# Mamba layers, normalisation, bilinear rotations, Fourier attention and FP8 feed-forward

A Trainium2 kernel in Tile, and a series of changes to it. Each change is traced through the code, then its result is given.

The kernel runs four stages in turn: `_mamba`, `_norms_and_pool`, `_bilinear` and `_tokens`, each opening its own pools and passing results through DRAM scratch, the statistics tiles or the feature tiles. In `_mamba` the sequence is cut into 8 chunks of 512 columns, and each unit is one chunk, one layer and one pair of batches. The generator `front` computes normalisation, convolution, projections and step sizes of the next unit, while `back` runs the state scan of the current one; the two alternate at each `yield`. TensorE broadcasts and reduces through PSUM, ScalarE applies activations and copies, VectorE runs the scans, and GpSimd forms the low parts and the products with C. Tile derives every semaphore from tile accesses, and the PSUM pools of `_mamba` (1 + 4 + 2 + 1 banks) fill all eight banks, so tag `mm` has a single slot.

## The inputs

The reference program's inputs, by name, type and shape:

~~~text
x: float32 [4, 96, 64, 64]
L0_conv_ln_g: float32 [2, 96]
L0_conv_ln_b: float32 [2, 96]
L0_conv_in_w: float32 [2, 96, 384]
L0_conv_conv_w: float32 [2, 192, 4]
L0_conv_conv_b: float32 [2, 192]
L0_conv_xproj_w: float32 [2, 192, 38]
L0_conv_dt_w: float32 [2, 6, 192]
L0_conv_dt_b: float32 [2, 192]
L0_conv_A_log: float32 [2, 192, 16]
L0_conv_Dp: float32 [2, 192]
L0_conv_out_w: float32 [2, 192, 96]
L0_conv_gp_w: float32 [96, 96]
L0_conv_gp_b: float32 [96]
L0_conv_fus_w: float32 [96, 192]
L0_conv_fus_b: float32 [96]
L0_conv_bn_g: float32 [96]
L0_conv_bn_b: float32 [96]
L1_conv_weight: float32 [96, 96, 96]
L1_conv_bias: float32 [96]
L1_conv_mask: float32 [96, 96, 96]
L2_attn_w1: float32 [192, 96]
L2_attn_bn1_gamma: float32 [192]
L2_attn_bn1_beta: float32 [192]
L2_attn_bn1_mean: float32 [192]
L2_attn_bn1_var: float32 [192]
L2_attn_r: float32 [192, 192]
L2_attn_i: float32 [192, 192]
L2_attn_rb: float32 [192]
L2_attn_ib: float32 [192]
L2_attn_w2: float32 [96, 192]
L2_attn_bn2_gamma: float32 [96]
L2_attn_bn2_beta: float32 [96]
L2_attn_bn2_mean: float32 [96]
L2_attn_bn2_var: float32 [96]
L2_ffn_W1: float32 [384, 96]
L2_ffn_b1: float32 [384]
L2_ffn_W2: float32 [96, 384]
L2_ffn_b2: float32 [96]
L3_attn_w1: float32 [192, 96]
L3_attn_bn1_gamma: float32 [192]
L3_attn_bn1_beta: float32 [192]
L3_attn_bn1_mean: float32 [192]
L3_attn_bn1_var: float32 [192]
L3_attn_r: float32 [192, 192]
L3_attn_i: float32 [192, 192]
L3_attn_rb: float32 [192]
L3_attn_ib: float32 [192]
L3_attn_w2: float32 [96, 192]
L3_attn_bn2_gamma: float32 [96]
L3_attn_bn2_beta: float32 [96]
L3_attn_bn2_mean: float32 [96]
L3_attn_bn2_var: float32 [96]
L3_ffn_W1: float32 [384, 96]
L3_ffn_b1: float32 [384]
L3_ffn_W2: float32 [96, 384]
L3_ffn_b2: float32 [96]
~~~

## The kernel

This version passes the check below.

~~~python
import math
from contextlib import ExitStack
import concourse.bass as bass
import concourse.tile as tile
from concourse import mybir
from concourse.masks import make_identity
from concourse._compat import with_exitstack
F32 = mybir.dt.float32
F32R = mybir.dt.float32r
I32 = mybir.dt.int32
F16 = mybir.dt.float16
BF16 = mybir.dt.bfloat16
F8 = mybir.dt.float8e5
AF = mybir.ActivationFunctionType
ALU = mybir.AluOpType
AX = mybir.AxisListType
PSUM = bass.MemoryType.PSUM
DRAM = bass.MemoryType.DRAM
B, C, L = 4, 96, 4096
HW = 64
NL = 2
DS = 16
DIN = 192
DTR = 6
TC = 512
NCH = L // TC
H = 192
NI, NJ = 128, 32
HID = 384
NHC = HID // 128
EPS = 1e-5
NROT = C // 2 + 1
CW = 1024
_V_LNG, _V_LNB = 0, 2
_V_GPB, _V_FUSB, _V_BNG, _V_BNB, _V_L1B = 4, 5, 6, 7, 8
_V_ATT = 9
_NV = _V_ATT + 2 * 8
def _load(nc, pool, src, shape, name, dtype=F32):
    t = pool.tile(shape, dtype, name=name, tag=name)
    nc.sync.dma_start(t, src)
    return t
def _mamba(ctx, tc, io, w, fd, fstats, xstats):
    nc = tc.nc
    wp = ctx.enter_context(tc.tile_pool(name="mw", bufs=1))
    work = ctx.enter_context(tc.tile_pool(name="mwork", bufs=2))
    scan = ctx.enter_context(tc.tile_pool(name="mscan", bufs=2))
    ps_mm = ctx.enter_context(tc.tile_pool(name="mps", bufs=1, space=PSUM))
    ps_dl = ctx.enter_context(tc.tile_pool(name="mpsdl", bufs=2, space=PSUM))
    ps_du = ctx.enter_context(tc.tile_pool(name="mpsdu", bufs=1, space=PSUM))
    ps_y = ctx.enter_context(tc.tile_pool(name="mpsy", bufs=1, space=PSUM))
    vec, ident = w["vec"], w["ident"]
    def stage(name, shape, tag, at, size):
        n = math.prod(shape[1:])
        t = scan.tile([128, size, TC], F32, name=name, tag=tag).rearrange("p a m -> p (a m)")[: shape[0], at : at + n]
        return t.rearrange("p (a m) -> p a m", a=shape[1]) if len(shape) == 3 else t
    def staged(src, name, *where):
        t = stage(name, *where)
        nc.sync.dma_start(t, src)
        return t
    pv = _load(nc, wp, io["pvec"], [128, NL * 6], "pvec")
    a_log = staged(io["a_log"], "a_log", [128, NL * 24], "dbx", 0, 2)
    xp = _load(nc, wp, io["xp"].rearrange("l h c m -> c l h m"), [128, NL, 2, DTR + 256], "xp")
    dt_w = _load(nc, wp, io["dt_w"].rearrange("l r d -> r l d"), [64, NL, 256], "dt_w")
    out_w = _load(nc, wp, io["out_w"].rearrange("l h c m -> c l h m"), [128, NL, 2, C], "out_w")
    fus_w = _load(nc, wp, io["fus_wT"][0:C, :], [C, C], "fus_w")
    selF = staged(io["k_sel"].rearrange("c (j m) -> c j m", j=4), "selF", [128, 4, 128], "dbx", 0, 2)
    red = _load(nc, wp, io["k_red"].rearrange("c (j m) -> c j m", j=4), [128, 4, 32], "red")
    ctr = _load(nc, wp, io["k_center"], [C, C], "ctr")
    mean1 = wp.tile([C, 1], F32, name="mean1", tag="mean1")
    nc.gpsimd.memset(mean1, 1.0 / C)
    sel = wp.tile([128, 4, 128], F32R, name="sel", tag="sel")
    nc.vector.tensor_copy(sel, selF)
    aneg = wp.tile([128, NL * 24], F32, name="aneg", tag="aneg")
    nc.scalar.activation(aneg, a_log, AF.Exp)
    nc.vector.tensor_scalar(aneg, aneg, -1.0, None, ALU.mult)
    wk, wz = [], []
    for l in range(NL):
        iw = staged(io["in_w"][l], f"iw{l}", [C, 2 * DIN], "hs", 0, 4)
        cw = staged(io["conv_w"][l], f"cw{l}", [C + 1, 4, DIN], "hc", 0, 4)
        p_b = ps_mm.tile([128, TC], F32, name=f"p_b{l}", tag="mm")
        nc.tensor.matmul(p_b[C : C + 1, 0 : 2 * DIN], vec[:, _V_LNB + l : _V_LNB + l + 1], iw, start=True, stop=True)
        ig = stage(f"ig{l}", [C + 1, 2 * DIN], "dbx", 0, 2)
        nc.vector.tensor_scalar(ig[:C], iw, vec[:, _V_LNG + l : _V_LNG + l + 1], None, ALU.mult)
        nc.scalar.copy(ig[C:], p_b[C : C + 1, 0 : 2 * DIN])
        t = wp.tile([C + 1, 4, DIN], F32, name=f"wk{l}", tag=f"wk{l}")
        nc.vector.tensor_tensor(t, cw, ig[:, None, 0:DIN].to_broadcast([C + 1, 4, DIN]), ALU.mult)
        wk.append(t)
        t = wp.tile([C + 1, DIN], F32, name=f"wz{l}", tag=f"wz{l}")
        nc.vector.tensor_copy(t, ig[:, DIN:])
        wz.append(t)
    hst, hn_buf, dtb = {}, {}, {}
    for l in range(NL):
        for pr in range(2):
            hst[pr, l] = wp.tile([128, 48], F32, name=f"hst{pr}_{l}", tag=f"hst{pr}_{l}")
            nc.gpsimd.memset(hst[pr, l], 0.0)
        for b in range(B):
            hn_buf[b, l] = wp.tile([C + 1, 3 + TC], F32, name=f"hn{b}_{l}", tag=f"hn{b}_{l}")
            nc.gpsimd.memset(hn_buf[b, l][:, 0:3], 0.0)
            nc.gpsimd.memset(hn_buf[b, l][C:, 3:], 1.0)
    for n in range(2):
        dtb[n] = wp.tile([64, TC], F32, name=f"dt{n}", tag=f"dt{n}")
        nc.gpsimd.memset(dtb[n], 0.0)
    def col(l, n, k):
        at = l * 6 + n * 2 + (k == 2)
        return pv[:, at : at + 1]
    def mm(u, shape=None):
        return ps_mm.tile(shape or [128, TC], F32, name=f"mm_{u}", tag="mm")
    def front(unit, s_in, got):
        ch, l, pr = unit
        u = f"{ch}_{l}_{pr}"
        bs = (2 * pr, 2 * pr + 1)
        def tl(tag, shape=None, dtype=F32, bufs=None):
            kw = {} if bufs is None else {"bufs": bufs}
            return work.tile(shape or [128, TC], dtype, name=f"{tag}_{u}", tag=tag, **kw)
        xc = {}
        for n, b in enumerate(bs):
            p = mm(f"xc{n}{u}", [C, TC])
            nc.tensor.matmul(p, ctr, s_in[b], start=True, stop=True)
            xc[b] = tl(f"xc{n}", [C, TC], bufs=1)
            nc.scalar.copy(xc[b], p)
            yield
        p_v = mm(f"v{u}", [128, 8])
        sqs = []
        for n, b in enumerate(bs):
            sq = tl("sq", [C, TC])
            nc.scalar.activation(sq, xc[b], AF.Square)
            sqs.append(sq)
        for n in range(2):
            for j in range(4):
                nc.tensor.matmul(
                    p_v[:, n * 4 + j : n * 4 + j + 1], sqs[n][:, j * 128 : (j + 1) * 128], mean1, start=True, stop=True
                )
        yield
        ve = tl("ve", [128, 8])
        nc.vector.tensor_scalar(ve, p_v, EPS, None, ALU.add)
        r = tl("r", [128, 8])
        it = tl("it", [128, 8], I32)
        nc.vector.tensor_single_scalar(it, ve.bitcast(I32), 1, op=ALU.logical_shift_right)
        nc.vector.tensor_scalar(r.bitcast(I32), it, -1.0, float(0x5F3759DF), ALU.mult, ALU.add)
        a = tl("ra", [128, 8])
        nc.vector.tensor_scalar(ve, ve, -0.5, None, ALU.mult)
        for _ in range(4):
            nc.vector.tensor_tensor(a, r, r, ALU.mult)
            nc.vector.tensor_tensor(a, a, ve, ALU.mult)
            nc.vector.scalar_tensor_tensor(r, a, 1.5, r, ALU.add, ALU.mult)
        yield
        for n, b in enumerate(bs):
            p = mm(f"r{n}{u}", [C, TC])
            for j in range(4):
                nc.tensor.matmul(
                    p[:, j * 128 : (j + 1) * 128],
                    r[:, n * 4 + j : n * 4 + j + 1].to_broadcast([128, C]),
                    ident,
                    start=True,
                    stop=True,
                )
            hn = hn_buf[b, l]
            if ch:
                nc.scalar.copy(hn[:, 0:3], hn[:, TC:])
            nc.vector.tensor_tensor(hn[:C, 3:], p, xc[b], ALU.mult)
            yield
        def per_tile(weights, k, taps):
            p = mm(f"pt{k}{u}{len(taps)}")
            for i, (t, off) in enumerate(taps):
                fl = dict(start=(i == 0), stop=(i == len(taps) - 1))
                cols = slice(off, off + TC)
                if k < 2:
                    nc.tensor.matmul(p, weights[l][:, t, 0:128] if t is not None else weights[l][:, 0:128], hn_buf[bs[k], l][:, cols], **fl)
                else:
                    for n in range(2):
                        wt = weights[l][:, t, 128:DIN] if t is not None else weights[l][:, 128:DIN]
                        nc.tensor.matmul(p[64 * n : 64 * n + 64], wt, hn_buf[bs[n], l][:, cols], **fl)
            return p
        xcv, zs = [], []
        for k in range(3):
            p = per_tile(wk, k, [(t, t) for t in range(4)])
            t = tl(f"xcv{k}")
            nc.scalar.activation(t, p, AF.Silu, bias=col(l, 0, k))
            xcv.append(t)
            yield
        for k in range(3):
            p = per_tile(wz, k, [(None, 3)])
            t = tl(f"zs{k}")
            nc.scalar.activation(t, p, AF.Silu)
            zs.append(t)
            yield
        def proj(p, n, c0, c1):
            nc.tensor.matmul(p, xp[:, l, 0, c0:c1], xcv[n], start=True, stop=False)
            rows = slice(64 * n, 64 * n + 64)
            nc.tensor.matmul(p, xp[rows, l, 1, c0:c1], xcv[2][rows], start=False, stop=True)
        dt = dtb[pr]
        p = mm(f"dt{u}")
        for n in range(2):
            proj(p[32 * n : 32 * n + DTR], n, 0, DTR)
        for n in range(2):
            nc.scalar.copy(dt[32 * n : 32 * n + DTR], p[32 * n : 32 * n + DTR])
        yield
        bc = []
        for n in range(2):
            for c0, nm in ((DTR, "bb"), (DTR + 128, "cc")):
                p = mm(f"{nm}{n}{u}")
                proj(p, n, c0, c0 + 128)
                t = tl(f"{nm}{n}")
                nc.scalar.copy(t, p)
                bc.append(t)
                yield
        bb, cc = bc[0::2], bc[1::2]
        parts = []
        for k in range(3):
            p = mm(f"d{k}{u}")
            if k < 2:
                nc.tensor.matmul(p, dt_w[32 * k : 32 * k + DTR, l, 0:128], dt[32 * k : 32 * k + DTR], start=True, stop=True)
            else:
                nc.tensor.matmul(p, dt_w[:, l, 128:256], dt, start=True, stop=True)
            dl = tl("dl", bufs=1)
            _softplus(nc, tl, dl, p, col(l, 1, k))
            dh = tl("dh", dtype=F32R, bufs=4)
            nc.scalar.copy(dh, dl)
            yield
            du = tl("du")
            nc.vector.tensor_tensor(du, dl, xcv[k], ALU.mult)
            uh = tl("uh", dtype=F32R, bufs=4)
            nc.scalar.copy(uh, du)
            lo = tl("dlo", dtype=F32R, bufs=4)
            nc.gpsimd.tensor_tensor(lo, dl, dh.bitcast(F32), ALU.subtract)
            ul = tl("ulo", dtype=F32R, bufs=4)
            nc.gpsimd.tensor_tensor(ul, du, uh.bitcast(F32), ALU.subtract)
            parts.append((dh, lo, uh, ul))
            yield
        got.append((s_in, xcv, zs, bb, cc, parts))
    def back(unit, s_in, xcv, zs, bb, cc, parts):
        ch, l, pr = unit
        u = f"{ch}_{l}_{pr}"
        bs = (2 * pr, 2 * pr + 1)
        ys = []
        for k in range(3):
            dh, dlo, uh, ulo = parts[k]
            p_y = ps_y.tile([128, TC], F32, name=f"py_{u}_{k}", tag="py")
            for r in range(4):
                hs = scan.tile([128, 4, TC], F32, name=f"hs_{u}_{k}_{r}", tag="hs")
                for i0 in (0, 2):
                    p_dl = ps_dl.tile([128, 2, TC], F32, name=f"pdl_{u}_{k}_{r}_{i0}", tag="pdl")
                    p_du = ps_du.tile([128, 2, TC], F32, name=f"pdu_{u}_{k}_{r}_{i0}", tag="pdu")
                    for p, hi, lo in ((p_dl, dh, dlo), (p_du, uh, ulo)):
                        for src, first in ((hi, True), (lo, False)):
                            for i in (0, 1):
                                rows = slice(32 * (i0 + i), 32 * (i0 + i) + 32)
                                nc.tensor.matmul(p[:, i, :], sel[rows, r, :], src[rows], start=first, stop=not first)
                    dbx = scan.tile([128, 2, TC], F32, name=f"dbx_{u}_{k}_{r}_{i0}", tag="dbx")
                    bsrc = bb[k] if k < 2 else bb[i0 // 2]
                    nc.vector.tensor_tensor(dbx, p_du, bsrc[:, None, :].to_broadcast([128, 2, TC]), ALU.mult)
                    for i in (0, 1):
                        g = 4 * (i0 + i) + r
                        ga = l * 24 + (g if k < 2 else 16 + g % 8)
                        nc.scalar.activation(p_dl[:, i, :], p_dl[:, i, :], AF.Exp, scale=aneg[:, ga : ga + 1])
                        st = k * 16 + r * 4 + i0 + i
                        nc.vector.tensor_tensor_scan(
                            hs[:, i0 + i, :], p_dl[:, i, :], dbx[:, i, :], hst[pr, l][:, st : st + 1], ALU.mult, ALU.add
                        )
                    yield
                st = k * 16 + r * 4
                nc.scalar.copy(hst[pr, l][:, st : st + 4], hs[:, :, TC - 1])
                hc = scan.tile([128, 4, TC], F32, name=f"hc_{u}_{k}_{r}", tag="hc")
                for i0 in (0, 2):
                    csrc = cc[k] if k < 2 else cc[i0 // 2]
                    sl = slice(i0, i0 + 2)
                    nc.gpsimd.tensor_tensor(hc[:, sl, :], hs[:, sl, :], csrc[:, None, :].to_broadcast([128, 2, TC]), ALU.mult)
                for i in range(4):
                    nc.tensor.matmul(
                        p_y[32 * i : 32 * i + 32], red[:, r, :], hc[:, i, :], start=(r == 0), stop=(r == 3)
                    )
            y = work.tile([128, TC], F32, name=f"y{k}_{u}", tag=f"y{k}", bufs=1)
            nc.vector.scalar_tensor_tensor(y, xcv[k], col(l, 2, k), p_y, ALU.mult, ALU.add)
            nc.vector.tensor_tensor(y, y, zs[k], ALU.mult)
            ys.append(y)
        for n, b in enumerate(bs):
            p = mm(f"o{n}{u}", [C, TC])
            nc.tensor.matmul(p, out_w[:, l, 0, :], ys[n], start=True, stop=False)
            rows = slice(64 * n, 64 * n + 64)
            nc.tensor.matmul(p, out_w[rows, l, 1, :], ys[2][rows], start=False, stop=True)
            s = work.tile([C, TC], F32, name=f"s_{u}_{n}", tag=f"s{l}_{b if l == 0 else n}", bufs=1)
            nc.vector.tensor_tensor(s, p, s_in[b], ALU.add)
            yield
            if l + 1 < NL:
                seq[b, ch, l + 1] = s
            else:
                cols = slice(ch * TC, (ch + 1) * TC)
                p_f = mm(f"f{n}{u}", [C, TC])
                nc.tensor.matmul(p_f, fus_w, s, start=True, stop=True)
                ft = work.tile([C, TC], F32, name=f"ft_{u}_{n}", tag="ft", bufs=1)
                nc.scalar.copy(ft, p_f)
                nc.sync.dma_start(fd[b][:, cols], ft)
                nc.vector.bn_stats(fstats[:, b, ch, :], ft)
                yield
    def load(ch):
        for b in range(B):
            xt = work.tile([C, TC], F32, name=f"x_{b}_{ch}", tag=f"x{b}", bufs=1)
            nc.sync.dma_start(xt, io["x"][b, :, ch * TC : (ch + 1) * TC])
            nc.vector.bn_stats(xstats[:, b, ch, :], xt)
            seq[b, ch, 0] = xt
    seq = {}
    units = [(ch, l, pr) for ch in range(NCH) for l in range(NL) for pr in range(2)]
    def begin(unit, got):
        ch, l, pr = unit
        if l == 0 and pr == 0:
            load(ch)
        return front(unit, {b: seq[b, ch, l] for b in (2 * pr, 2 * pr + 1)}, got)
    got = []
    for _ in begin(units[0], got):
        pass
    for n, unit in enumerate(units):
        now, got = got[0], []
        nxt = begin(units[n + 1], got) if n + 1 < len(units) else iter(())
        for _ in back(unit, *now):
            next(nxt, None)
        for _ in nxt:
            pass
def _softplus(nc, tl, out, p, bias):
    nc.scalar.activation(out, p, AF.Softplus, bias=bias)
def _rsqrt(nc, pool, var, shape, name):
    ve = pool.tile(shape, F32, name=f"{name}_ve", tag="rs_ve")
    nc.vector.tensor_scalar(ve, var, EPS, None, ALU.add)
    r = pool.tile(shape, F32, name=f"{name}_r", tag="rs_r")
    nc.scalar.activation(r, ve, AF.Sqrt)
    nc.vector.reciprocal(r, r)
    a = pool.tile(shape, F32, name=f"{name}_a", tag="rs_a")
    nc.vector.tensor_tensor(a, r, r, ALU.mult)
    nc.vector.tensor_tensor(a, a, ve, ALU.mult)
    nc.vector.tensor_scalar(a, a, -0.5, 1.5, ALU.mult, ALU.add)
    nc.vector.tensor_tensor(r, r, a, ALU.mult)
    return r
def _norms_and_pool(ctx, tc, io, w, fd, f_all, fstats, xstats, p2):
    nc = tc.nc
    wp = ctx.enter_context(tc.tile_pool(name="nw", bufs=1))
    work = ctx.enter_context(tc.tile_pool(name="nwork", bufs=2))
    big = ctx.enter_context(tc.tile_pool(name="nbig", bufs=1))
    ps = ctx.enter_context(tc.tile_pool(name="nps", bufs=2, space=PSUM))
    vec = w["vec"]
    gp_w = _load(nc, wp, io["gp_wT"], [C, C], "gp_w")
    fus_g = _load(nc, wp, io["fus_wT"][C : 2 * C, :], [C, C], "fus_g")
    grp = _load(nc, wp, io["k_group"], [C, C], "grp")
    def small(name, n=B):
        return work.tile([C, n], F32, name=name, tag=name)
    xmv = work.tile([C, B, 2], F32, name="xmv", tag="xmv")
    fmv = work.tile([C, B, 2], F32, name="fmv", tag="fmv")
    for b in range(B):
        nc.vector.bn_aggr(xmv[:, b, :], xstats[:, b])
        nc.vector.bn_aggr(fmv[:, b, :], fstats[:, b])
    p_g = ps.tile([C, B], F32, name="p_g", tag="ps")
    nc.tensor.matmul(p_g, gp_w, xmv[:, :, 0], start=True, stop=True)
    gp = small("gp")
    nc.scalar.activation(gp, p_g, AF.Relu, bias=vec[:, _V_GPB : _V_GPB + 1])
    p_c = ps.tile([C, B], F32, name="p_c", tag="ps")
    nc.tensor.matmul(p_c, fus_g, gp, start=True, stop=True)
    cb = small("cb")
    nc.vector.tensor_scalar(cb, p_c, vec[:, _V_FUSB : _V_FUSB + 1], None, ALU.add)
    mb = small("mb")
    nc.vector.tensor_tensor(mb, fmv[:, :, 0], cb, ALU.add)
    mu = small("mu", 1)
    nc.vector.tensor_reduce(mu, mb, AX.X, ALU.add)
    nc.vector.tensor_scalar(mu, mu, 1.0 / B, None, ALU.mult)
    dv = small("dv")
    nc.vector.tensor_scalar(dv, mb, mu, None, ALU.subtract)
    nc.vector.tensor_tensor(dv, dv, dv, ALU.mult)
    nc.vector.tensor_tensor(dv, dv, fmv[:, :, 1], ALU.add)
    var = small("var", 1)
    nc.vector.tensor_reduce(var, dv, AX.X, ALU.add)
    nc.vector.tensor_scalar(var, var, 1.0 / B, None, ALU.mult)
    rstd = _rsqrt(nc, work, var, [C, 1], "bn")
    scl = small("scl", 1)
    nc.vector.tensor_tensor(scl, rstd, vec[:, _V_BNG : _V_BNG + 1], ALU.mult)
    shf = small("shf")
    nc.vector.tensor_scalar(shf, cb, mu, scl, ALU.subtract, ALU.mult)
    nc.vector.tensor_scalar(shf, shf, vec[:, _V_BNB : _V_BNB + 1], None, ALU.add)
    PW = HW + 2
    gpad = [big.tile([C, PW, PW], F32, name=f"gpad{i}", tag=f"gpad{i}") for i in range(2)]
    for g in gpad:
        nc.gpsimd.memset(g, 0.0)
    for b in range(B):
        gst = work.tile([C, NCH, 6], F32, name=f"gst{b}", tag="gst")
        for ch in range(NCH):
            fc = f_all[b][:, ch * TC : (ch + 1) * TC]
            xt = work.tile([C, TC], F32, name=f"xr_{b}_{ch}", tag="xr", bufs=4)
            nc.sync.dma_start(xt, io["x"][b, :, ch * TC : (ch + 1) * TC])
            nc.sync.dma_start(fc, fd[b][:, ch * TC : (ch + 1) * TC])
            nc.scalar.activation(fc, fc, AF.Identity, bias=shf[:, b : b + 1], scale=scl)
            nc.vector.tensor_tensor(fc, fc, xt, ALU.add)
            nc.vector.bn_stats(gst[:, ch, :], fc)
        gmv = small(f"gmv{b}", 2)
        nc.vector.bn_aggr(gmv, gst)
        p_m = ps.tile([C, 1], F32, name=f"p_m{b}", tag="ps")
        nc.tensor.matmul(p_m, grp, gmv[:, 0:1], start=True, stop=True)
        gm = small(f"gm{b}", 1)
        nc.scalar.copy(gm, p_m)
        dd = small(f"dd{b}", 1)
        nc.vector.tensor_tensor(dd, gmv[:, 0:1], gm, ALU.subtract)
        nc.vector.scalar_tensor_tensor(dd, dd, dd, gmv[:, 1:2], ALU.mult, ALU.add)
        p_v = ps.tile([C, 1], F32, name=f"p_v{b}", tag="ps")
        nc.tensor.matmul(p_v, grp, dd, start=True, stop=True)
        gr = _rsqrt(nc, work, p_v, [C, 1], f"gn{b}")
        nc.vector.tensor_scalar(gr, gr, 1.0 / 9.0, None, ALU.mult)
        g = gpad[b % 2]
        x3 = f_all[b].rearrange("c (y x) -> c y x", x=HW)
        nc.vector.tensor_scalar(g[:, 1 : HW + 1, 1 : HW + 1], x3, gm, gr, ALU.subtract, ALU.mult)
        rows = big.tile([C, PW, HW], F32, name=f"rows{b}", tag="rows")
        nc.vector.tensor_tensor(rows, g[:, :, 0:HW], g[:, :, 1 : HW + 1], ALU.add)
        nc.vector.tensor_tensor(rows, rows, g[:, :, 2 : HW + 2], ALU.add)
        pt = big.tile([C, HW, HW], F32, name=f"pt{b}", tag="pt", bufs=2)
        nc.vector.tensor_tensor(pt, rows[:, 0:HW, :], rows[:, 1 : HW + 1, :], ALU.add)
        nc.vector.tensor_tensor(pt, pt, rows[:, 2 : HW + 2, :], ALU.add)
        for r in range(2):
            nc.sync.dma_start(p2[b][r * C : (r + 1) * C, :], pt.rearrange("c y x -> c (y x)"))
def _bilinear(ctx, tc, io, w, f_all, p2, tok):
    nc = tc.nc
    wp = ctx.enter_context(tc.tile_pool(name="bw", bufs=1))
    stage = ctx.enter_context(tc.tile_pool(name="bst", bufs=2))
    work = ctx.enter_context(tc.tile_pool(name="bwork", bufs=3))
    ps = ctx.enter_context(tc.tile_pool(name="bps", bufs=2, space=PSUM))
    ps_t = ctx.enter_context(tc.tile_pool(name="bpst", bufs=2, space=PSUM))
    bias = w["vec"][:, _V_L1B : _V_L1B + 1]
    NK = 7
    wk = wp.tile([C, NROT, C], F32, name="wk", tag="wk")
    for k0 in range(0, NROT, NK):
        part = []
        for n, (lo, hi) in (("1", (0, NROT)), ("2", (1, NROT - 1))):
            a, e = max(k0, lo), min(k0 + NK, hi)
            wt = stage.tile([C, NK, C], F32, name=f"wt{n}_{k0}", tag=f"wt{n}")
            mt = stage.tile([C, NK, C], F32, name=f"mt{n}_{k0}", tag=f"mt{n}")
            nc.sync.dma_start(wt[:, : e - a, :], io["bw" + n][:, a - lo : e - lo, :])
            nc.sync.dma_start(mt[:, : e - a, :], io["bm" + n][:, a - lo : e - lo, :])
            out = wk[:, a:e, :] if n == "1" else wt[:, : e - a, :]
            nc.vector.tensor_tensor(out, wt[:, : e - a, :], mt[:, : e - a, :], ALU.mult)
            part.append((a, e, wt))
        a, e, wt = part[1]
        nc.vector.tensor_tensor(wk[:, a:e, :], wk[:, a:e, :], wt[:, : e - a, :], ALU.add)
    for b in range(B):
        for q in range(L // CW):
            cols = slice(q * CW, (q + 1) * CW)
            p0 = work.tile([C, CW], F32, name=f"p0_{b}_{q}", tag="p0", bufs=2)
            nc.sync.dma_start(p0, p2[b][0:C, cols])
            p_y = ps.tile([C, CW], F32, name=f"py2_{b}_{q}", tag="py2")
            for k in range(NROT):
                z = work.tile([C, CW], F32, name=f"z_{b}_{q}_{k}", tag="z")
                if k == 0:
                    nc.scalar.activation(z, p0, AF.Square)
                else:
                    rot = work.tile([C, CW], F32, name=f"rot_{b}_{q}_{k}", tag="rot", bufs=8)
                    nc.sync.dma_start(rot, p2[b][k : k + C, cols])
                    nc.vector.tensor_tensor(z, p0, rot, ALU.mult)
                for n in range(CW // 512):
                    nc.tensor.matmul(
                        p_y[:, n * 512 : (n + 1) * 512],
                        wk[:, k, :],
                        z[:, n * 512 : (n + 1) * 512],
                        start=(k == 0),
                        stop=(k == NROT - 1),
                    )
            nc.vector.scalar_tensor_tensor(f_all[b][:, cols], p_y, bias, f_all[b][:, cols], ALU.add, ALU.add)
        xv = f_all[b].rearrange("c (i j) -> c j i", j=NJ)
        tt = stage.tile([128, NJ, C], F32, name=f"tt{b}", tag="tt", bufs=1)
        for j0 in range(0, NJ, 4):
            p_t = ps_t.tile([128, 4, C], F32, name=f"pt_{b}_{j0}", tag="pst")
            for j in range(4):
                nc.tensor.transpose(p_t[:, j, :], xv[:, j0 + j, :], w["ident"][:C, :C])
            nc.scalar.copy(tt[:, j0 : j0 + 4, :], p_t)
        nc.sync.dma_start(tok[b], tt)
def _tokens(ctx, tc, io, w, tok, out):
    nc = tc.nc
    wp = ctx.enter_context(tc.tile_pool(name="tw", bufs=1))
    slots = ctx.enter_context(tc.tile_pool(name="tslot", bufs=4))
    work = ctx.enter_context(tc.tile_pool(name="twork", bufs=2))
    ps_x = ctx.enter_context(tc.tile_pool(name="tpsx", bufs=2, space=PSUM))
    ps = ctx.enter_context(tc.tile_pool(name="tps", bufs=4, space=PSUM))
    vec, ident = w["vec"], w["ident"]
    SLOT = 2 * NJ * C
    ident16 = wp.tile([128, 128], BF16, name="ident16", tag="ident16")
    nc.vector.tensor_copy(ident16, ident)
    one = wp.tile([1, 128], F32, name="one", tag="one")
    nc.gpsimd.memset(one, 1.0)
    bd = _load(nc, wp, io["k_bd"].rearrange("p (a m) -> p a m", a=2), [128, 2, 256], "bd")
    ibd = _load(nc, wp, io["k_ibd"].rearrange("p (a m) -> p a m", a=3), [128, 3, 128], "ibd")
    prm = []
    for i in range(2):
        d = {}
        bn1 = work.tile([C + 1, 4, H], F32, name=f"bn1_{i}", tag="ld1", bufs=1)
        nc.sync.dma_start(bn1, io["bn1"][i])
        s1 = _rsqrt(nc, work, bn1[:, 3, :], [C + 1, H], f"s1_{i}")
        nc.vector.tensor_tensor(s1, s1, bn1[:, 0, :], ALU.mult)
        d["w1"] = _load(nc, wp, io["w1T"][i], [C + 1, H], f"w1_{i}")
        nc.vector.tensor_tensor(d["w1"][:C], d["w1"][:C], s1[:C], ALU.mult)
        nc.vector.tensor_tensor(s1, s1, bn1[:, 2, :], ALU.mult)
        nc.vector.tensor_tensor(d["w1"][C:], bn1[C:, 1, :], s1[C:], ALU.subtract)
        bn2 = work.tile([C, 4, C], F32, name=f"bn2_{i}", tag="ld1", bufs=1)
        nc.sync.dma_start(bn2, io["bn2"][i])
        s2 = _rsqrt(nc, work, bn2[:, 3, :], [C, C], f"s2_{i}")
        nc.vector.tensor_tensor(s2, s2, bn2[:, 0, :], ALU.mult)
        d["w2"] = _load(nc, wp, io["w2T"][i].rearrange("(h p) c -> p h c", h=2), [C, 2, C], f"w2_{i}")
        for h in range(2):
            nc.vector.tensor_tensor(d["w2"][:, h], d["w2"][:, h], s2, ALU.mult)
        d["sh2"] = wp.tile([1, C], F32, name=f"sh2_{i}", tag=f"sh2_{i}")
        nc.vector.tensor_tensor(d["sh2"], bn2[0:1, 2, :], s2[0:1], ALU.mult)
        nc.vector.tensor_tensor(d["sh2"], bn2[0:1, 1, :], d["sh2"], ALU.subtract)
        at = _V_ATT + i * 8
        for k, n in enumerate(("rd", "id", "rb", "ib")):
            d[n] = [vec[:, at + 2 * k + h : at + 2 * k + h + 1] for h in range(2)]
        nid = wp.tile([C, 2], F32, name=f"nid_{i}", tag=f"nid_{i}")
        nc.vector.tensor_scalar(nid, vec[:, at + 2 : at + 4], -1.0, None, ALU.mult)
        d["nid"] = [nid[:, h : h + 1] for h in range(2)]
        def quantised(name, src, shape, dtype):
            t = work.tile(shape, F32, name=f"{name}_f_{i}", tag="ld2", bufs=1)
            nc.sync.dma_start(t, src)
            q = work.tile(shape, F8, name=f"{name}_q_{i}", tag="ldq", bufs=1)
            nc.vector.tensor_copy(q, t, saturate=False)
            r = wp.tile(shape, dtype, name=f"{name}_{i}", tag=f"{name}_{i}")
            nc.vector.tensor_copy(r, q)
            return r
        d["fw1"] = quantised("fw1", io["fw1T"][i], [C, HID], BF16)
        d["fw2"] = quantised("fw2", io["fw2T"][i].rearrange("(h p) c -> p h c", h=NHC), [128, NHC, C], BF16)
        d["fb1"] = quantised("fb1", io["fb1"][i], [128, NHC], F32)
        d["fb2"] = quantised("fb2", io["fb2"][i], [128, 4 * C], F16)
        prm.append(d)
    def slot(name, dtype=F32):
        return slots.tile([128, SLOT if dtype == F32 else 2 * SLOT], dtype, name=name, tag="slot")
    def layernorm(u, t, out_dtype):
        s = slot(f"ln_{u}")
        xc = s[:, 0 : NJ * C].rearrange("p (j c) -> p j c", j=NJ)
        sq = s[:, NJ * C :].rearrange("p (j c) -> p j c", j=NJ)
        m = work.tile([128, NJ], F32, name=f"m_{u}", tag="m")
        nc.vector.tensor_reduce(m, t, AX.X, ALU.add)
        nc.vector.tensor_scalar(m, m, 1.0 / C, None, ALU.mult)
        nc.vector.tensor_tensor(xc, t, m.unsqueeze(2).to_broadcast([128, NJ, C]), ALU.subtract)
        nc.scalar.activation(sq, xc, AF.Square)
        v = work.tile([128, NJ], F32, name=f"v_{u}", tag="v")
        nc.vector.tensor_reduce(v, sq, AX.X, ALU.add)
        nc.vector.tensor_scalar(v, v, 1.0 / C, None, ALU.mult)
        r = _rsqrt(nc, work, v, [128, NJ], f"ln_{u}").unsqueeze(2).to_broadcast([128, NJ, C])
        if out_dtype == F32:
            nc.vector.tensor_tensor(xc, xc, r, ALU.mult)
            return xc
        q = work.tile([128, NJ, C], out_dtype, name=f"lnq_{u}", tag="lnq", bufs=1)
        nc.vector.tensor_tensor(q, xc, r, ALU.mult, saturate=False)
        return q
    def table(u, name, j0):
        t = work.tile([128, 4, 256], F32, name=f"{name}_{u}_{j0}", tag="tab", bufs=3)
        nc.sync.dma_start(t, io[name][:, j0 : j0 + 4, :])
        return t
    def attention(u, d, t):
        ln = layernorm(f"a{u}", t, F32)
        dst = slot(f"d_{u}").rearrange("p (j h) -> p j h", j=NJ)
        for j0 in range(0, NJ, 4):
            p_t = ps.tile([C, 4, 128], F32, name=f"plt_{u}_{j0}", tag="ps")
            for j in range(4):
                nc.tensor.transpose(p_t[:, j, :], ln[:, j0 + j, :], ident)
            lnT = work.tile([C + 1, 4, 128], F32, name=f"lnT_{u}_{j0}", tag="lnT")
            nc.gpsimd.memset(lnT[C:, :, :], 1.0)
            nc.scalar.copy(lnT[:C], p_t)
            for j in range(0, 4, 2):
                p_h = ps.tile([128, 2, H], F32, name=f"ph_{u}_{j0}_{j}", tag="ps")
                for jj in range(2):
                    nc.tensor.matmul(p_h[:, jj, :], lnT[:, j + jj, :], d["w1"], start=True, stop=True)
                nc.vector.tensor_scalar(dst[:, j0 + j : j0 + j + 2, :], p_h, 0.0, None, ALU.max)
        a1 = [slot(f"a1{n}_{u}").rearrange("p (j h) -> p j h", j=NJ) for n in "ri"]
        for j0 in range(0, NJ, 4):
            tab = table(u, "k_fwd", j0)
            for j in range(0, 4, 2):
                for n in range(2):
                    p_a = ps.tile([128, 2, H], F32, name=f"pa_{u}_{j0}_{j}_{n}", tag="ps")
                    for jj in range(2):
                        nc.tensor.matmul(
                            p_a[:, jj, :],
                            tab[:, j + jj, n * 128 : (n + 1) * 128],
                            dst[:, j0 + j + jj, :],
                            start=True,
                            stop=True,
                        )
                    nc.scalar.copy(a1[n][:, j0 + j : j0 + j + 2, :], p_a)
        a2 = []
        for n in range(2):
            s = slot(f"a2{n}_{u}").rearrange("p (h k) -> p h k", k=32)
            for h in range(2):
                hs = slice(h * C, (h + 1) * C)
                nc.vector.transpose(s[:, hs, :], a1[n][:, :, hs].rearrange("p j h -> p h j"))
            a2.append(s)
        vs = slot(f"v_{u}").rearrange("p (n c k) -> p n c k", n=2, k=32)
        for k0 in range(0, 32, 4):
            zs = []
            for h in range(2):
                p_x = ps_x.tile([C, 4, 2, 128], F32, name=f"px_{u}_{k0}_{h}", tag="px")
                for k in range(4):
                    for n in range(2):
                        nc.tensor.matmul(
                            p_x[:, k].rearrange("p a m -> p (a m)"),
                            a2[n][:, h * C : (h + 1) * C, k0 + k],
                            bd[:, n, :],
                            start=(n == 0),
                            stop=(n == 1),
                        )
                x = work.tile([C, 4, 2, 128], F32, name=f"cross_{u}_{k0}_{h}", tag="cross")
                nc.scalar.activation(x[:, :, 0, :], p_x[:, :, 1, :], AF.Identity, bias=d["rb"][h], scale=d["nid"][h])
                nc.scalar.activation(x[:, :, 1, :], p_x[:, :, 0, :], AF.Identity, bias=d["ib"][h], scale=d["id"][h])
                z = work.tile([C, 4, 2, 128], F32, name=f"zz_{u}_{k0}_{h}", tag="zz", bufs=4)
                nc.vector.scalar_tensor_tensor(
                    z.rearrange("p k a m -> p (k a m)"),
                    p_x.rearrange("p k a m -> p (k a m)"),
                    d["rd"][h],
                    x.rearrange("p k a m -> p (k a m)"),
                    ALU.mult,
                    ALU.add,
                )
                nc.vector.tensor_scalar(z, z, 0.0, None, ALU.max)
                zs.append(z)
            for k in range(0, 4, 2):
                p_v = ps.tile([128, 2, 2, C], F32, name=f"pv_{u}_{k0}_{k}", tag="ps")
                for kk in range(2):
                    for n in range(2):
                        for h in range(2):
                            nc.tensor.matmul(
                                p_v[:, kk, n, :], zs[h][:, k + kk, n, :], d["w2"][:, h, :], start=(h == 0), stop=(h == 1)
                            )
                for n in range(2):
                    o = vs[:, n, :, k0 + k : k0 + k + 2].rearrange("p c k -> p k c")
                    nc.scalar.copy(o, p_v[:, :, n, :])
        gs = slot(f"g_{u}").rearrange("p (n j c) -> p n j c", n=2, c=C)
        for c0 in range(0, C, 16):
            for n in range(2):
                p_g = ps.tile([128, 16, 32], F32, name=f"pg_{u}_{c0}_{n}", tag="ps")
                for m in range(2):
                    nc.tensor.matmul(
                        p_g.rearrange("p c k -> p (c k)"),
                        ibd[:, (0, 2, 1, 0)[2 * n + m], :],
                        vs[:, m, c0 : c0 + 16, :].rearrange("p c k -> p (c k)"),
                        start=(m == 0),
                        stop=(m == 1),
                    )
                nc.vector.transpose(gs[:, n, :, c0 : c0 + 16].rearrange("p j c -> p c j"), p_g)
        for j0 in range(0, NJ, 4):
            tab = table(u, "k_inv", j0)
            p_o = ps.tile([128, 4, C], F32, name=f"poo_{u}_{j0}", tag="ps")
            for j in range(4):
                nc.tensor.matmul(p_o[:, j, :], one, d["sh2"], start=True, stop=False)
                for n in range(2):
                    nc.tensor.matmul(
                        p_o[:, j, :], tab[:, j, n * 128 : (n + 1) * 128], gs[:, n, j0 + j, :], start=False, stop=(n == 1)
                    )
            nc.vector.tensor_tensor(t[:, j0 : j0 + 4, :], p_o, t[:, j0 : j0 + 4, :], ALU.add)
    def ffn(u, d, t):
        q = layernorm(f"f{u}", t, F8)
        q16 = slot(f"q16_{u}", BF16)[:, 0 : NJ * C].rearrange("p (j c) -> p j c", j=NJ)
        nc.scalar.copy(q16, q)
        for j0 in range(0, NJ, 4):
            p_t = ps.tile([C, 4, 128], BF16, name=f"pqt_{u}_{j0}", tag="ps")
            for j in range(4):
                nc.tensor.transpose(p_t[:, j, :], q16[:, j0 + j, :], ident16)
            qT = work.tile([C, 512], BF16, name=f"qT_{u}_{j0}", tag="qT")
            nc.vector.tensor_copy(qT, p_t.rearrange("p j i -> p (j i)"))
            r = work.tile([128, NHC, 512], F16, name=f"r_{u}_{j0}", tag="r")
            for hc in range(NHC):
                p_f = ps.tile([128, 512], F32, name=f"pf1_{u}_{j0}_{hc}", tag="ps")
                nc.tensor.matmul(p_f, d["fw1"][:, hc * 128 : (hc + 1) * 128], qT, start=True, stop=True)
                y = work.tile([128, 512], F16, name=f"y16_{u}_{j0}_{hc}", tag="y16")
                nc.scalar.copy(y, p_f)
                nc.vector.tensor_scalar(r[:, hc, :], y, d["fb1"][:, hc : hc + 1], 0.0, ALU.add, ALU.max)
            hq = work.tile([128, NHC, 512], F8, name=f"hq_{u}_{j0}", tag="hq")
            nc.vector.tensor_copy(hq, r, saturate=False)
            p_o = ps.tile([128, 4, C], F32, name=f"pf2_{u}_{j0}", tag="ps")
            for j in range(4):
                for hc in range(NHC):
                    nc.tensor.matmul(
                        p_o[:, j, :], hq[:, hc, j * 128 : (j + 1) * 128], d["fw2"][:, hc, :], start=(hc == 0), stop=(hc == NHC - 1)
                    )
            o = work.tile([128, 4 * C], F16, name=f"o16_{u}_{j0}", tag="o16")
            nc.scalar.copy(o, p_o.rearrange("p j c -> p (j c)"))
            o2 = work.tile([128, 4 * C], F16, name=f"o2_{u}_{j0}", tag="o2")
            nc.vector.tensor_tensor(o2, o, d["fb2"], ALU.add)
            tj = t[:, j0 : j0 + 4, :].rearrange("p j c -> p (j c)")
            nc.vector.tensor_tensor(tj, tj, o2, ALU.add)
    ts = {}
    def finish(b):
        t = ts[b]
        oT = slot(f"oT_{b}")[:C, 0:L]
        ov = oT.rearrange("c (i j) -> c j i", j=NJ)
        for j0 in range(0, NJ, 4):
            p_t = ps.tile([C, 4, 128], F32, name=f"pot_{b}_{j0}", tag="ps")
            for j in range(4):
                nc.tensor.transpose(p_t[:, j, :], t[:, j0 + j, :], ident)
            nc.scalar.copy(ov[:, j0 : j0 + 4, :], p_t)
        nc.sync.dma_start(out[b], oT)
    for b0 in range(0, B, 2):
        pair = range(b0, min(b0 + 2, B))
        for b in pair:
            ts[b] = work.tile([128, NJ, C], F32, name=f"t_{b}", tag="t")
            nc.sync.dma_start(ts[b], tok[b])
        for i in range(2):
            for b in pair:
                attention(f"{b}_{i}", prm[i], ts[b])
            for b in pair:
                ffn(f"{b}_{i}", prm[i], ts[b])
        for b in pair:
            finish(b)
@with_exitstack
def kernel_body(ctx: ExitStack, tc: tile.TileContext, io, out):
    nc = tc.nc
    cp = ctx.enter_context(tc.tile_pool(name="common", bufs=1))
    dp = ctx.enter_context(tc.tile_pool(name="scratch", bufs=1, space=DRAM))
    w = _shared(nc, cp, io)
    p2 = [dp.tile([2 * C, L], F32, name=f"p2_{b}", tag=f"p2_{b}") for b in range(B)]
    tok = [dp.tile([128, NJ, C], F32, name=f"tok_{b}", tag=f"tok_{b}") for b in range(B)]
    fd = [dp.tile([C, L], F32, name=f"fd_{b}", tag=f"fd_{b}") for b in range(B)]
    with tc.tile_pool(name="stats", bufs=1) as fp:
        fstats = fp.tile([C, B, NCH, 6], F32, name="fstats", tag="fstats")
        xstats = fp.tile([C, B, NCH, 6], F32, name="xstats", tag="xstats")
        with ExitStack() as c:
            _mamba(c, tc, io, w, fd, fstats, xstats)
        with tc.tile_pool(name="features", bufs=1) as ap:
            f_all = [ap.tile([C, L], F32, name=f"f_{b}", tag=f"f_{b}") for b in range(B)]
            with ExitStack() as c:
                _norms_and_pool(c, tc, io, w, fd, f_all, fstats, xstats, p2)
            with ExitStack() as c:
                _bilinear(c, tc, io, w, f_all, p2, tok)
    with ExitStack() as c:
        _tokens(c, tc, io, w, tok, out)
def _shared(nc, cp, io):
    w = {}
    w["vec"] = _load(nc, cp, io["vec"], [C, _NV], "vec")
    w["eps"] = cp.tile([128, 1], F32, name="eps", tag="eps")
    nc.gpsimd.memset(w["eps"], EPS)
    w["ident"] = cp.tile([128, 128], F32, name="ident", tag="ident")
    make_identity(nc, w["ident"])
    return w
def _layout(np, x):
    f = lambda a: np.ascontiguousarray(a)
    g = lambda n: np.asarray(x[n])
    io = {}
    io["x"] = f(g("x").reshape(B, C, L))
    vec = np.zeros((C, _NV), np.float32)
    vec[:, _V_LNG : _V_LNG + 2] = g("L0_conv_ln_g").T
    vec[:, _V_LNB : _V_LNB + 2] = g("L0_conv_ln_b").T
    for at, n in ((_V_GPB, "gp_b"), (_V_FUSB, "fus_b"), (_V_BNG, "bn_g"), (_V_BNB, "bn_b")):
        vec[:, at] = g("L0_conv_" + n)
    vec[:, _V_L1B] = g("L1_conv_bias")
    for i in range(2):
        p = f"L{2 + i}_attn_"
        cols = [np.diagonal(g(p + "r")), np.diagonal(g(p + "i")), g(p + "rb"), g(p + "ib")]
        for k, c in enumerate(cols):
            at = _V_ATT + i * 8 + k * 2
            vec[:, at : at + 2] = c.reshape(2, C).T
    io["vec"] = vec
    io["in_w"] = f(g("L0_conv_in_w"))
    split = lambda a, ax: [np.take(a, np.arange(128), ax), np.take(a, np.r_[128:DIN, 128:DIN], ax)]
    xw = g("L0_conv_xproj_w")
    rep = lambda a: np.tile(a, (1, 1, 8))
    xw = np.concatenate([xw[:, :, :DTR], rep(xw[:, :, DTR : DTR + DS]), rep(xw[:, :, DTR + DS :])], axis=2)
    io["xp"] = f(np.stack(split(xw, 1), axis=1))
    dw = g("L0_conv_dt_w")
    io["dt_w"] = np.zeros((NL, 64, 256), np.float32)
    for n in range(2):
        io["dt_w"][:, 32 * n : 32 * n + DTR, 0:128] = dw[:, :, :128]
        io["dt_w"][:, 32 * n : 32 * n + DTR, 128 + 64 * n : 192 + 64 * n] = dw[:, :, 128:]
    al = g("L0_conv_A_log").reshape(NL, 24, 8, DS)
    io["a_log"] = f(al.transpose(2, 3, 0, 1).reshape(128, NL * 24))
    io["out_w"] = f(np.stack(split(g("L0_conv_out_w"), 1), axis=1))
    io["conv_w"] = f(np.broadcast_to(g("L0_conv_conv_w").transpose(0, 2, 1)[:, None], (NL, C + 1, 4, DIN)))
    pv = [split(g("L0_conv_" + n), 1) for n in ("conv_b", "dt_b", "Dp")]
    io["pvec"] = f(np.stack([np.stack(x, axis=1) for x in pv], axis=1).transpose(3, 0, 1, 2).reshape(128, NL * 6))
    io["fus_wT"] = f(g("L0_conv_fus_w").T)
    io["gp_wT"] = f(g("L0_conv_gp_w").T)
    c = np.arange(C)[:, None]
    k = np.arange(NROT)[None, :]
    d = (c + k) % C
    for n, name in (("bw", "weight"), ("bm", "mask")):
        a = g("L1_conv_" + name)
        io[n + "1"] = f(a[:, c, d].transpose(1, 2, 0))
        io[n + "2"] = f(a[:, d, c].transpose(1, 2, 0)[:, 1 : NROT - 1])
    both = lambda n: [g(f"L{2 + i}_{n}") for i in range(2)]
    io["w1T"] = np.zeros((2, C + 1, H), np.float32)
    io["w1T"][:, :C] = np.stack([a.T for a in both("attn_w1")])
    io["w2T"] = f(np.stack([a.T for a in both("attn_w2")]))
    for n, rows in (("bn1", C + 1), ("bn2", C)):
        v = np.stack([np.stack(both(f"attn_{n}_{k}")) for k in ("gamma", "beta", "mean", "var")], axis=1)
        io[n] = f(np.broadcast_to(v[:, None], (2, rows) + v.shape[1:]))
    io["fw1T"] = f(np.stack([a.T for a in both("ffn_W1")]))
    io["fw2T"] = f(np.stack([a.T for a in both("ffn_W2")]))
    io["fb1"] = f(np.stack([a.reshape(NHC, 128).T for a in both("ffn_b1")]))
    io["fb2"] = f(np.stack([np.broadcast_to(np.tile(a, 4), (128, 4 * C)) for a in both("ffn_b2")]))
    return io
def _constants(np):
    k = {}
    sel = np.zeros((4, 32, 4, 8, DS), np.float32)
    red = np.zeros((8, DS, 4, 32), np.float32)
    for j in range(4):
        for d in range(8):
            sel[:, 8 * j + d, j, d, :] = 1.0
            red[d, :, j, 8 * j + d] = 1.0
    k["k_sel"] = sel.reshape(128, 4 * 128)
    k["k_red"] = red.reshape(128, 4 * 32)
    k["k_center"] = np.eye(C) - 1.0 / C
    grp = np.kron(np.eye(C // 3), np.full((3, 3), 1.0 / 3.0))
    k["k_group"] = grp.astype(np.float32)
    i = np.arange(NI)
    j = np.arange(NJ)
    th = 2.0 * np.pi / L * ((32 * i[:, None, None] + j[None, :, None]) * i[None, None, :] % L)
    root = math.sqrt(L)
    k["k_fwd"] = np.concatenate([np.cos(th), -np.sin(th)], axis=2)
    th = th.transpose(2, 1, 0)
    k["k_inv"] = np.concatenate([np.cos(th), -np.sin(th)], axis=2)
    th = 2.0 * np.pi / NJ * (np.outer(j, j) % NJ)
    co, si = np.kron(np.eye(4), np.cos(th)), np.kron(np.eye(4), np.sin(th))
    k["k_bd"] = np.concatenate([co, -si, si, co], axis=1) / root
    k["k_ibd"] = np.concatenate([co, si, -si], axis=1) / root
    return {n: np.ascontiguousarray(a, np.float32) for n, a in k.items()}
def kernel(**inputs):
    import numpy as _np
    import concourse.bacc as _bacc
    from concourse.bass_utils import run_bass_kernel_spmd as _run
    nc = _bacc.Bacc("TRN2", target_bir_lowering=False, num_devices=1)
    arrays = {f"in_{n}": a for n, a in {**_layout(_np, inputs), **_constants(_np)}.items()}
    io = {n[3:]: nc.dram_tensor(n, a.shape, F32, kind="ExternalInput").ap() for n, a in arrays.items()}
    out = nc.dram_tensor("out", (B, C, L), F32, kind="ExternalOutput").ap()
    with tile.TileContext(nc) as tc:
        kernel_body(tc, io, out)
    r = _run(nc, [arrays], core_ids=[0])
    return r.results[0]["out"].reshape(B, C, HW, HW)
~~~

## The check

Each version is built for the chip and then run in the instruction-level simulator with its race detector on. The run must end, and the outputs must be finite and agree with the reference within bounds. A version can fail by a data race (a PSUM bank conflict among them), a semaphore race, a deadlock, NaN or inf, wrong values, a read of memory that it has not written, or a refusal by the build. The simulator fills memory that was never written with NaN and refuses most reads of bytes that still belong to an earlier tile. Tile gives a tile its slot at its first write; tiles of one tag take their slots in the order in which the code first writes them, while other ready work may be reordered; a deadlock over slots is found when the kernel is built.

## Change 1, to the kernel above

~~~diff
--- before.py
+++ after.py
@@ -316,7 +316,17 @@
         for _ in nxt:
             pass
 def _softplus(nc, tl, out, p, bias):
-    nc.scalar.activation(out, p, AF.Softplus, bias=bias)
+    n = out.shape[0]
+    x = tl("sp_x", bufs=1); e = tl("sp_e", bufs=1); a = tl("sp_a", bufs=1)
+    nc.scalar.activation(x, p, AF.Identity, bias=bias)
+    nc.scalar.activation(e, x, AF.Abs)
+    nc.scalar.activation(e, e, AF.Exp, scale=-1.0)
+    nc.vector.tensor_scalar(a, e, 1.0, -1.0, ALU.add, ALU.add)
+    nc.vector.tensor_tensor(a, e, a, ALU.subtract)
+    nc.scalar.activation(e, e, AF.Ln, bias=1.0)
+    nc.vector.tensor_tensor(e, a, e, ALU.add)
+    nc.vector.tensor_scalar(x, x, 0.0, None, ALU.max)
+    nc.vector.tensor_tensor(out, x, e, ALU.add)
 def _rsqrt(nc, pool, var, shape, name):
     ve = pool.tile(shape, F32, name=f"{name}_ve", tag="rs_ve")
     nc.vector.tensor_scalar(ve, var, EPS, None, ALU.add)
~~~

The change replaces the single Softplus activation in `_softplus` with a chain of Identity, Abs, Exp, Ln and vector steps over three new work tiles, `sp_x`, `sp_e` and `sp_a`. Two things are to be checked: whether the rewritten chain yields log(1 + exp(x)) within bounds from its in-place updates of `e` and `a`, and whether the three added tags fit in SBUF beside the pools open in `_mamba`.

`nc.scalar.activation(e, e, AF.Exp, scale=-1.0)` leaves e = exp(-|x|), at most 1. The two vector steps on `a` form e - ((e + 1) - 1), the part of e lost when 1 + e is rounded. Both read `e` before `nc.scalar.activation(e, e, AF.Ln, bias=1.0)` overwrites it, and Tile orders that write behind those reads. `Ln` sees the same rounded sum, so adding `a` gives log(1 + e) to within fp32 rounding and the error of the `Ln` table, and max(x, 0) + log(1 + exp(-|x|)) equals log(1 + exp(x)). No `yield` lies inside `_softplus`, so each tile's last read precedes the next call's first write, and one slot per tag closes no circle.

`mwork` holds 57 slots of 2 KiB: 2 xc, 2 sq, 6 xcv, 6 zs, 8 bb and cc, 1 dl, 16 dh/uh/dlo/ulo, 2 du, 3 y, 6 s, 1 ft, 4 x. Three more make 120 KiB. `common`, `stats` and `mw` take about 42 KiB and `mscan` 40, so about 202 KiB stands against the roughly 208 usable on the Trainium skill's "SBUF — State Buffer" page.

Verdict: it passes the check.

Result: the version passed the check.

## Change 2, on top of change 1

~~~diff
--- before.py
+++ after.py
@@ -113,6 +113,7 @@
             kw = {} if bufs is None else {"bufs": bufs}
             return work.tile(shape or [128, TC], dtype, name=f"{tag}_{u}", tag=tag, **kw)
         xc = {}
+        p_v = mm(f"v{u}", [128, 8])
         for n, b in enumerate(bs):
             p = mm(f"xc{n}{u}", [C, TC])
             nc.tensor.matmul(p, ctr, s_in[b], start=True, stop=True)
@@ -212,18 +213,18 @@
                 nc.tensor.matmul(p, dt_w[32 * k : 32 * k + DTR, l, 0:128], dt[32 * k : 32 * k + DTR], start=True, stop=True)
             else:
                 nc.tensor.matmul(p, dt_w[:, l, 128:256], dt, start=True, stop=True)
-            dl = tl("dl", bufs=1)
+            dl = tl("dl")
             _softplus(nc, tl, dl, p, col(l, 1, k))
-            dh = tl("dh", dtype=F32R, bufs=4)
+            dh = tl(f"dh{k}", dtype=F32R)
             nc.scalar.copy(dh, dl)
             yield
             du = tl("du")
             nc.vector.tensor_tensor(du, dl, xcv[k], ALU.mult)
-            uh = tl("uh", dtype=F32R, bufs=4)
+            uh = tl(f"uh{k}", dtype=F32R)
             nc.scalar.copy(uh, du)
-            lo = tl("dlo", dtype=F32R, bufs=4)
+            lo = tl(f"dlo{k}", dtype=F32R)
             nc.gpsimd.tensor_tensor(lo, dl, dh.bitcast(F32), ALU.subtract)
-            ul = tl("ulo", dtype=F32R, bufs=4)
+            ul = tl(f"ulo{k}", dtype=F32R)
             nc.gpsimd.tensor_tensor(ul, du, uh.bitcast(F32), ALU.subtract)
             parts.append((dh, lo, uh, ul))
             yield
~~~

The change adds an earlier `p_v = mm(...)` call in `front`, gives `dl` the pool's two buffers, and splits `dh`, `uh`, `dlo` and `ulo` into per-`k` tags with two buffers each. Two things are to be checked: whether the enlarged `mwork` pool fits in SBUF with the other pools of `_mamba`, and whether the added `p_v` tile leaves the one `mm` slot free for the `xc` matmuls.

`mwork` in the version it starts from holds 60 slots of 2 KiB: 2 xc, 2 sq, 6 xcv, 6 zs, 8 bb and cc, 1 dl, 3 sp, 16 dh/uh/dlo/ulo, 2 du, 3 y, 6 s, 1 ft, 4 x. `dl = tl("dl")` takes the pool's `bufs=2`, one slot more. Tags such as `dh{k}` for k = 0, 1, 2 at two buffers make six slots where `bufs=4` made four, so the four families add eight. The pool becomes 69 slots, 138 KiB, plus 0.25 KiB for the [128, 8] tiles.

`common`, `stats` and `mw` hold about 42 KiB, so about 180 KiB is spoken for ahead of `mscan`. That pool needs two buffers each of `dbx` (4 KiB), `hs` (8 KiB) and `hc` (8 KiB), 40 KiB. The Trainium skill's "SBUF — State Buffer" page leaves about 208 KiB usable, so only about 28 KiB remains.

The first `p_v` tile is never written and takes no `mm` slot; the later call rebinds the name. The build stops at `mscan` for want of space.

Verdict: the build refuses it.

Result: the version was refused by the build.

~~~text
ValueError: Not enough space for pool "mscan" with 40 kb per partition, max_allocated=0 in MemoryType.SB. There was 27.8125 kb per partition left
  Pool allocated at kernel.py:46
  line 831, in kernel: kernel_body(tc, io, out)
~~~

## Change 3, to the kernel above

~~~diff
--- before.py
+++ after.py
@@ -113,6 +113,7 @@
             kw = {} if bufs is None else {"bufs": bufs}
             return work.tile(shape or [128, TC], dtype, name=f"{tag}_{u}", tag=tag, **kw)
         xc = {}
+        p_v = mm(f"v{u}", [128, 8])
         for n, b in enumerate(bs):
             p = mm(f"xc{n}{u}", [C, TC])
             nc.tensor.matmul(p, ctr, s_in[b], start=True, stop=True)
@@ -212,9 +213,9 @@
                 nc.tensor.matmul(p, dt_w[32 * k : 32 * k + DTR, l, 0:128], dt[32 * k : 32 * k + DTR], start=True, stop=True)
             else:
                 nc.tensor.matmul(p, dt_w[:, l, 128:256], dt, start=True, stop=True)
-            dl = tl("dl", bufs=1)
+            dl = tl("dl")
             _softplus(nc, tl, dl, p, col(l, 1, k))
-            dh = tl("dh", dtype=F32R, bufs=4)
+            dh = tl(f"dh{k}", dtype=F32R)
             nc.scalar.copy(dh, dl)
             yield
             du = tl("du")
~~~

The change adds an earlier `p_v = mm(...)` call in `front`, gives `dl` two buffers, and replaces the four-buffer `dh` tag with per-`k` tags of two buffers. Two things are to be checked: whether the added `p_v` tile leaves the one `mm` slot free for the `xc` matmuls, and whether the extra `dl` and `dh` buffers fit in SBUF beside the pools open in `_mamba`.

The first `p_v = mm(f"v{u}", [128, 8])` has no writer and no reader: the `xc` loop touches only `p`, and the later `p_v = mm(f"v{u}", [128, 8])` rebinds the name before the eight variance matmuls. Tile gives a slot at the first write, so the unwritten tile never holds the one `mm` bank. Each `xc` matmul finds that bank once the previous tile has been read out, and `ve` reads the tile whose eight columns were written.

`dl` goes from one slot to two, and `dh0`, `dh1`, `dh2` at two buffers make six where `bufs=4` made four. `mwork` rises from 57 slots of 2 KiB to 60, which is 120 KiB plus 0.25 KiB of [128, 8] tiles. With about 42 KiB in `common`, `stats` and `mw`, and 40 KiB in `mscan`, the total is about 202 KiB against the roughly 208 usable on the Trainium skill's "SBUF — State Buffer" page. A `dh{k}` slot returns two units later, after the `back` that reads it has been written in the code, so no wait points forward.

Verdict: it passes the check.

Result: the version passed the check.

## Change 4, to the kernel above

~~~diff
--- before.py
+++ after.py
@@ -49,21 +49,14 @@
     ps_du = ctx.enter_context(tc.tile_pool(name="mpsdu", bufs=1, space=PSUM))
     ps_y = ctx.enter_context(tc.tile_pool(name="mpsy", bufs=1, space=PSUM))
     vec, ident = w["vec"], w["ident"]
-    def stage(name, shape, tag, at, size):
-        n = math.prod(shape[1:])
-        t = scan.tile([128, size, TC], F32, name=name, tag=tag).rearrange("p a m -> p (a m)")[: shape[0], at : at + n]
-        return t.rearrange("p (a m) -> p a m", a=shape[1]) if len(shape) == 3 else t
-    def staged(src, name, *where):
-        t = stage(name, *where)
-        nc.sync.dma_start(t, src)
-        return t
+    stage = ctx.enter_context(tc.tile_pool(name="mstage", bufs=1))
     pv = _load(nc, wp, io["pvec"], [128, NL * 6], "pvec")
-    a_log = staged(io["a_log"], "a_log", [128, NL * 24], "dbx", 0, 2)
+    a_log = _load(nc, stage, io["a_log"], [128, NL * 24], "a_log")
     xp = _load(nc, wp, io["xp"].rearrange("l h c m -> c l h m"), [128, NL, 2, DTR + 256], "xp")
     dt_w = _load(nc, wp, io["dt_w"].rearrange("l r d -> r l d"), [64, NL, 256], "dt_w")
     out_w = _load(nc, wp, io["out_w"].rearrange("l h c m -> c l h m"), [128, NL, 2, C], "out_w")
     fus_w = _load(nc, wp, io["fus_wT"][0:C, :], [C, C], "fus_w")
-    selF = staged(io["k_sel"].rearrange("c (j m) -> c j m", j=4), "selF", [128, 4, 128], "dbx", 0, 2)
+    selF = _load(nc, stage, io["k_sel"].rearrange("c (j m) -> c j m", j=4), [128, 4, 128], "selF")
     red = _load(nc, wp, io["k_red"].rearrange("c (j m) -> c j m", j=4), [128, 4, 32], "red")
     ctr = _load(nc, wp, io["k_center"], [C, C], "ctr")
     mean1 = wp.tile([C, 1], F32, name="mean1", tag="mean1")
@@ -75,11 +68,13 @@
     nc.vector.tensor_scalar(aneg, aneg, -1.0, None, ALU.mult)
     wk, wz = [], []
     for l in range(NL):
-        iw = staged(io["in_w"][l], f"iw{l}", [C, 2 * DIN], "hs", 0, 4)
-        cw = staged(io["conv_w"][l], f"cw{l}", [C + 1, 4, DIN], "hc", 0, 4)
+        iw = stage.tile([C, 2 * DIN], F32, name=f"iw{l}", tag="iw")
+        nc.sync.dma_start(iw, io["in_w"][l])
+        cw = stage.tile([C + 1, 4, DIN], F32, name=f"cw{l}", tag="cw")
+        nc.sync.dma_start(cw, io["conv_w"][l])
         p_b = ps_mm.tile([128, TC], F32, name=f"p_b{l}", tag="mm")
         nc.tensor.matmul(p_b[C : C + 1, 0 : 2 * DIN], vec[:, _V_LNB + l : _V_LNB + l + 1], iw, start=True, stop=True)
-        ig = stage(f"ig{l}", [C + 1, 2 * DIN], "dbx", 0, 2)
+        ig = stage.tile([C + 1, 2 * DIN], F32, name=f"ig{l}", tag="ig")
         nc.vector.tensor_scalar(ig[:C], iw, vec[:, _V_LNG + l : _V_LNG + l + 1], None, ALU.mult)
         nc.scalar.copy(ig[C:], p_b[C : C + 1, 0 : 2 * DIN])
         t = wp.tile([C + 1, 4, DIN], F32, name=f"wk{l}", tag=f"wk{l}")
@@ -113,6 +108,7 @@
             kw = {} if bufs is None else {"bufs": bufs}
             return work.tile(shape or [128, TC], dtype, name=f"{tag}_{u}", tag=tag, **kw)
         xc = {}
+        p_v = mm(f"v{u}", [128, 8])
         for n, b in enumerate(bs):
             p = mm(f"xc{n}{u}", [C, TC])
             nc.tensor.matmul(p, ctr, s_in[b], start=True, stop=True)
~~~

The change moves the setup tiles from borrowed `scan` slots into a new one-buffer pool, `mstage`, and adds an earlier `p_v = mm(...)` call in `front`. Two things are to be checked: whether `mstage`, open for all of `_mamba`, fits in SBUF beside the other pools, and whether the added `p_v` tile leaves the one `mm` slot free for the `xc` matmuls.

`mstage` has five tags with one buffer each: `a_log` 192 bytes, `selF` 2048, `iw` 1536, `cw` 3072 and `ig` 1536, together 8384 bytes or about 8.2 KiB. `common`, `stats` and `mw` take about 42 KiB, `mwork` 57 slots of 2 KiB plus 0.25 KiB, and `mscan` still 40 KiB for `dbx`, `hs` and `hc`. The sum is about 204 KiB, below the roughly 208 usable on the Trainium skill's "SBUF — State Buffer" page. For l = 1, `iw`, `cw` and `ig` reuse the slots of l = 0, whose readers (the `p_b` matmul and the lines filling `ig`, `wk` and `wz`) all stand earlier in the code. Every part read is written: `ig[:C]` by VectorE and `ig[C:]` by ScalarE.

The first `p_v` is neither written nor read, because the later `p_v = mm(f"v{u}", [128, 8])` rebinds the name ahead of the variance matmuls. A slot comes only with a first write, so the single `mm` bank stays free for both `xc` matmuls, each released by its `nc.scalar.copy(xc[b], p)`.

Verdict: it passes the check.

Result: the version passed the check.
